# A change to a kernel

A Trainium2 kernel in raw Bass. Each change is traced through the code before it is run; then its result is given, and at the end why.

## The inputs

From the reference program:

~~~python
kernel_name = 'mk_decoder_postln_d2_seqx_r8_89e35b'
~~~

The reference program's inputs, by name, type and shape:

~~~text
x: float32 [32, 128, 128]
ctx_1024: float32 [32, 128, 128]
mask_BxS2_ff1: float32 [32, 128]
L0_attn_Wq: float32 [128, 128]
L0_attn_Wk: float32 [8, 128]
L0_attn_Wv: float32 [8, 128]
L0_xattn_Wq: float32 [128, 128]
L0_xattn_Wk: float32 [128, 128]
L0_xattn_Wv: float32 [128, 128]
L0_xattn_Wo: float32 [128, 128]
L0_ffn_wqkv: float32 [2, 128, 1536]
L0_ffn_q_scale: float32 [2, 64]
L0_ffn_k_scale: float32 [2, 64]
L0_ffn_wo: float32 [2, 512, 128]
L0_ffn_ln_g: float32 [2, 128]
L0_ffn_ln_b: float32 [2, 128]
L0_ffn_w1: float32 [2, 128, 682]
L0_ffn_b1: float32 [2, 682]
L0_ffn_w2: float32 [2, 341, 128]
L0_ffn_b2: float32 [2, 128]
L1_attn_W_kv_down: float32 [128, 128]
L1_attn_W_k_up: float32 [128, 128]
L1_attn_W_v_up: float32 [128, 128]
L1_attn_W_q: float32 [128, 128]
L1_attn_W_q_rope: float32 [128, 32]
L1_attn_W_k_rope: float32 [128, 32]
L1_attn_W_o: float32 [128, 128]
L1_xattn_wq: float32 [128, 128]
L1_xattn_wk: float32 [128, 128]
L1_xattn_wv: float32 [128, 128]
L1_xattn_ln_gamma: float32 [128]
L1_xattn_ln_beta: float32 [128]
L1_xattn_dense_w: float32 [128, 128]
L1_xattn_dense_b: float32 [128]
L1_ffn_in_proj_w: float32 [4, 384, 128]
L1_ffn_in_proj_b: float32 [4, 384]
L1_ffn_out_proj_w: float32 [4, 128, 128]
L1_ffn_out_proj_b: float32 [4, 128]
L1_ffn_ln1_w: float32 [4, 128]
L1_ffn_ln1_b: float32 [4, 128]
L1_ffn_lin1_w: float32 [4, 512, 128]
L1_ffn_lin1_b: float32 [4, 512]
L1_ffn_lin2_w: float32 [4, 128, 512]
L1_ffn_lin2_b: float32 [4, 128]
L1_ffn_ln2_w: float32 [4, 128]
L1_ffn_ln2_b: float32 [4, 128]
L1_ffn_gate_w: float32 [4, 128]
L1_ffn_gate_b: float32 [4]
~~~

## The kernel

This version passes the check below. Parts that the changes do not touch are left out, as marked.

~~~python
import numpy as np
import concourse.bass as bass
from concourse import mybir
F32 = mybir.dt.float32
F32R = mybir.dt.float32r
U32 = mybir.dt.uint32
BF16 = mybir.dt.bfloat16
ACT = mybir.ActivationFunctionType
ALU = mybir.AluOpType
AXX = mybir.AxisListType.X
B, S, D = 32, 128, 128
G = 4
NG = B // G
H, HD = 16, 8
HU = 4
NU = H // HU
LH, LD, WINDOW = 8, 64, 64
DEPTH = 2
HID = D * 4 * 2 // 3
HCH = [(0, 128), (128, 128), (256, HID - 256)]
RD = 32
E, DFF = 4, 512
# ... lines 23 to 28 stand in the diff
    a = ap.unsqueeze(dim)
    shape = list(a.shape)
    shape[dim] = n
    return a.broadcast_to(shape)
class Signal:
    def __init__(self, nc, name):
        self.name = name
        self.sem = nc.alloc_semaphore(name)
        self.base = CREDIT
    def __call__(self, n):
        return self.sem, n + self.base
class Signals:
    def __init__(self, nc):
        self.all = []
        self.hi_ready = self.new(nc, "hi_ready")
        self.lo_ready = self.new(nc, "lo_ready")
# ... lines 45 to 103 left out
        self.v_staged = self.new(nc, "v_staged")
        self.oe_ready = self.new(nc, "oe_ready")
        self.o_turned = self.new(nc, "o_turned")
        self.scored = self.new(nc, "scored")
        self.maxed = self.new(nc, "maxed")
        self.shifted = self.new(nc, "shifted")
        self.exped = self.new(nc, "exped")
        self.turned = self.new(nc, "turned")
        self.pt_ready = self.new(nc, "pt_ready")
        self.mixed = self.new(nc, "mixed")
        self.inverted = self.new(nc, "inverted")
        self.divided = self.new(nc, "divided")
        self.added = self.new(nc, "added")
        self.on_turned = self.new(nc, "on_turned")
        self.ot_ready = self.new(nc, "ot_ready")
        self.projected = self.new(nc, "projected")
# ... lines 120 to 132 left out
        self.spread = self.new(nc, "spread")
        self.vars = self.new(nc, "vars")
        self.rstd = self.new(nc, "rstd")
        self.nmean = self.new(nc, "nmean")
# ... lines 137 to 142 stand in the diff
    def new(self, nc, name):
        self.all.append(Signal(nc, name))
        return self.all[-1]
    def close(self, **counts):
        for signal in self.all:
            signal.base += counts.get(signal.name, 0)
def pipeline(eng, n, depth, step):
    head = (depth - 1) + (depth - 1) % 2
    for k in range(head):
        step(k, k % 2, [0 <= k - d < n for d in range(depth)])
    with eng.Fori(head // 2, n // 2) as i:
        for p in range(2):
# ... lines 155 to 160 stand in the diff
    place, at = {}, 0
    for name, n in parts:
        place[name] = (at, n)
        at += n
# ... lines 165 to 173 left out
WEIGHTS = ([("a_wq", D), ("a_wk", D), ("a_wv", D), ("x_wq", D), ("x_wk", D), ("x_wv", D), ("x_wo", D)]
           + [(f"f{d}_{n}", w) for d in range(DEPTH) for n, w in FFN]
           + [("m_down", D), ("m_q", 3 * D), ("m_k", 3 * D), ("m_v", D), ("m_o", D)]
           + [("y_wq", D), ("y_wkv", 2 * D), ("y_gamma", D), ("y_beta", D), ("y_dw", D), ("y_db", D),
              ("em", B)]
           + [("gate_w", E), ("gate_b", E)])
# ... lines 180 to 186 stand in the diff
        def _(pool):
            def stage(b, p):
                pool.wait_ge(*s.hi_ready(b + 1))
                pool.wait_ge(*s.lo_ready(b))
                if wide:
                    pool.tensor_tensor(m.LO[:, p], m.QKT[:, dyn(b, 1), :].rearrange("p a (t s) -> p (a t) s", t=4),
                                       m.HI[:, p], ALU.subtract).then_inc(s.lo_ready.sem, 1)
                else:
                    pool.tensor_tensor(m.LO[:, p, 0], m.QT[:, dyn(b * S, S)], m.HI[:, p, 0], ALU.subtract)
                    pool.tensor_tensor(m.LO[:, p, 2], m.KT[:, dyn(b * S, S)], m.HI[:, p, 2],
                                       ALU.subtract).then_inc(s.lo_ready.sem, 1)
                pool.wait_ge(*s.scored((b - 1) * NU))
                pool.wait_ge(*s.lo_ready(b + 1))
# ... lines 200 to 211 left out
            def step(k, p, on):
                if on[0]:
                    stage(k, p)
                if on[1] and not wide:
                    pool.wait_ge(*s.mixed((k - 2) * NU))
                    pool.tensor_copy(m.VS[:, 1 - p, :, 0:HD],
                                     m.V[:, dyn(k - 1, 1), :, :].rearrange("p a h d -> p (a h) d")
                                     ).then_inc(s.v_staged.sem, 1)
            pipeline(pool, B, 2, step)
        @block.tensor
        def _(pe):
            def mix(b, q, r):
                pe.wait_ge(*s.pt_ready(b * NU + r + 1))
                if r == 0:
                    pe.wait_ge(*s.v_staged(b + 1))
                    pe.wait_ge(*s.oe_ready(b))
                for j in range(HU):
                    last = pe.matmul(m.ps[6][32 * j:32 * j + 32, r * S:(r + 1) * S], m.VS[:, q, r * HU + j, :],
                                     m.PT[:, r % 2, j * S:(j + 1) * S], start=True, stop=True,
                                     skip_group_check=True)
                last.then_inc(s.mixed.sem, 1)
            def step(k, p, on):
                b, q = k - 1, 1 - p
                for r in range(NU):
                    if on[1]:
                        pe.wait_ge(*s.exped(b * NU + r + 1))
                        pe.wait_ge(*s.pt_ready(b * NU + r - 1))
# ... lines 239 to 242 left out
                    if on[0]:
                        pe.wait_ge(*s.staged(k + 1))
                        pe.wait_ge(*s.shifted(k * NU + r - NU + 1))
# ... lines 246 to 252 left out
                        last.then_inc(s.scored.sem, 1)
                    if w_out is not None and on[3] and r == 0:
                        pe.wait_ge(*s.divided(k - 2))
                        pe.transpose(m.ps[7][:, 0:S], m.ON[:, q, :], m.c("ident")).then_inc(s.on_turned.sem, 1)
                    if w_out is not None and on[3] and r == 1:
                        pe.wait_ge(*s.ot_ready(k - 2))
                        pe.matmul(m.ps[7][:, 0:D], m.OT[:, :], w_out, start=True,
                                  stop=True).then_inc(s.projected.sem, 1)
# ... lines 261 to 264 left out
                    if on[2] and r == 2:
                        pe.wait_ge(*s.oe_ready(k - 1))
                        pe.wait_ge(*(s.added if w_out is not None else s.divided)(k - 2))
# ... lines 268 to 270 left out
                        last.then_inc(s.o_turned.sem, 1)
            pipeline(pe, B, 4, step)
        @block.scalar
        def _(act):
            def evacuate(b, r):
                act.wait_ge(*s.turned(b * NU + r + 1))
                act.wait_ge(*s.mixed(b * NU + r - 1))
                act.activation(m.PT[:, r % 2, :], m.ps[4 + r % 2][:, :], ACT.Copy).then_inc(s.pt_ready.sem, 1)
            def exp(b, r):
                act.wait_ge(*s.shifted(b * NU + r + 1))
                act.activation(m.PR[:, r, :], m.PR[:, r, :], ACT.Exp, scale=scale).then_inc(s.exped.sem, 1)
            def step(k, p, on):
                for r in range(NU):
# ... lines 284 to 289 left out
                    if w_out is not None and on[3] and r == 0:
                        act.wait_ge(*s.on_turned(k - 2))
                        act.activation(m.OT[:, :], m.ps[7][:, 0:S], ACT.Copy).then_inc(s.ot_ready.sem, 1)
# ... lines 293 to 303 left out
        def _(dve):
# ... lines 305 to 315 left out
            def maximum(b, r):
                dve.wait_ge(*s.scored(b * NU + r + 1))
                dve.tensor_reduce(m.mx[:, r, :], m.ps[r][:, :].rearrange("p (j s) -> p j s", j=HU),
                                  AXX, ALU.max).then_inc(s.maxed.sem, 1)
# ... lines 320 to 335 left out
            def add(b, p):
# ... lines 337 to 343 left out
                dst = x if target == "x" else m.QT[:, dyn(b * S, S)]
# ... lines 345 to 367 left out
    s.close(hi_ready=B, lo_ready=B, staged=B, v_staged=B, scored=NU * B, maxed=NU * B, shifted=NU * B, exped=NU * B, turned=NU * B,
            pt_ready=NU * B, mixed=NU * B, oe_ready=B, o_turned=B, inverted=B, divided=B, added=B)
    if w_out is not None:
        s.close(on_turned=B, ot_ready=B, projected=B)
def ln_stats(dve, m, s, g, p, n, src, eps):
    for j in range(n):
        last = dve.bn_stats(m.st[:, p, j, :], src(j))
# ... lines 375 to 393 left out
        last = dve.tensor_scalar(dst(j), src(j), m.rv[:, p, j:j + 1], m.nm[:, p, j:j + 1], ALU.mult, ALU.add)
# ... lines 395 to 398 left out
def project(nc, m, s, *, ln, source, ctx, wq, wk, wv, bq=None, bk=None, bv=None, keep=False):
    v_at = 3 if ln else 1
    with nc.Block() as block:
        if ctx is not None:
            @block.sync
            def _(sp):
                def step(g, p, on):
                    sp.wait_ge(*s.v_done(g - 1))
                    sp.dma_start(m.CT[:, p, :], ctx[:, dyn(g * G * S, G * S)]).then_inc(s.ct_loaded[p].sem, 16)
                pipeline(sp, NG, 1, step)
# ... lines 409 to 431 left out
        def _(pe):
            def turn(g, p):
# ... lines 434 to 513 left out
    s.close(q_done=NG, k_done=NG, v_done=NG, q_ready=NG, k_ready=NG, v_ready=NG, xt_ready=NG)
    if source == "x":
        s.close(xn_ready=NG, x_turned=NG)
    if ln:
        s.close(stats=NG, means=NG, spread=NG, vars=NG, rstd=NG, nmean=NG, x_kept=NG)
    if keep:
        s.close(xt_kept=NG)
# ... lines 521 to 523 left out
def local_attention(nc, m, s, d):
    W = LH // 2
    wqkv, wo = m.w(f"f{d}_wqkv"), m.w(f"f{d}_wo")
    half = LD // 2
# ... lines 528 to 530 left out
        def _(dve):
            for i, (co, si, sc) in enumerate((("qcos", "qsin", "qs"), ("kcos", "ksin", "ks"))):
                sc = m.w(f"f{d}_{sc}")
                dve.tensor_tensor(fields.straight[:, i, :], m.c(co), sc, ALU.mult)
                dve.tensor_tensor(fields.swapped[:, i, 0:half], m.c(si)[:, 0:half], sc[:, half:LD], ALU.mult)
                dve.tensor_tensor(fields.swapped[:, i, half:LD], m.c(si)[:, half:LD], sc[:, 0:half],
                                  ALU.mult).then_inc(s.tables.sem, 1)
        @block.gpsimd
        def _(pool):
            pool.memset(fields.HT[:, :, 0:1], 0.0)
            pool.memset(fields.QZ[:, :, :], 0.0)
            pool.memset(fields.V[:, :, :, LD:LD + 1], 1.0)
    s.close(tables=2)
    with nc.Block() as block:
# ... lines 545 to 558 left out
            def step(k, p, on):
                if on[0]:
                    pool.wait_ge(*s.x_turned(k - 1))
                    pool.tensor_copy(fields.XS[:, p, :], m.X[:, dyn(k, 1), :].rearrange("p a d -> p (a d)")
                                     ).then_inc(s.xs_ready.sem, 1)
                if on[1]:
                    finish(0, k - 1, 1 - p, s.q_rot, s.q_ss, s.q_turned, s.q_norm)
                    finish(1, k - 1, 1 - p, s.k_rot, s.k_ss, s.k_turned, s.k_norm)
            pipeline(pool, B, 2, step)
        @block.tensor
        def _(pe):
# ... lines 570 to 572 left out
            def scores(b, u):
                pe.matmul(m.ps[4 + u][:, :], m.ident_bf[:, :], bcast(m.band_bf[:, :], 1, W),
                          start=True, stop=False, skip_group_check=True)
                for j in range(W):
                    h = u * W + j
                    last = pe.matmul(m.ps[4 + u][:, j * S:(j + 1) * S], fields.QZ[:, h, :],
                                     fields.KT[:, h // 2, :], start=False, stop=j == W - 1, skip_group_check=True)
                last.then_inc(s.scored.sem, 1)
# ... lines 581 to 615 left out
                    pe.transpose(m.ps[0][:, 0:S], fields.XS[:, p, :], m.c("ident")).then_inc(s.x_turned.sem, 1)
# ... lines 617 to 658 left out
        def _(act):
# ... lines 660 to 663 left out
            def exp(b, u):
                act.wait_ge(*s.shifted(2 * b + u + 1))
                act.activation(fields.PR[:, u, :], fields.PR[:, u, :], ACT.Exp, scale=8.0).then_inc(s.exped.sem, 1)
# ... lines 667 to 765 left out
    s.close(xs_ready=B, x_turned=B, ht_ready=B, q_done=B, k_done=B, v_done=B, q_sq=B, k_sq=B, q_rot=B, k_rot=B,
            q_ss=B, k_ss=B, q_norm=B, k_norm=B, q_turned=B, k_turned=B, q_ready=B, k_ready=B, v_ready=B,
            scored=2 * B, maxed=2 * B, shifted=2 * B, exped=2 * B, turned=2 * B, pt_ready=2 * B, mixed=2 * B,
            inverted=2 * B, divided=2 * B, on_turned=B, ot_ready=B, projected=B, added=B, floored=2 * B,
            powered=2 * B, parts_added=2 * B)
def gated_mlp(nc, m, s, d):
# ... lines 772 to 774 left out
    NC = len(HCH)
    with nc.Block() as block:
        @block.gpsimd
        def _(pool):
            def step(g, p, on):
                pool.wait_ge(*s.xn_ready(g - 1))
                pool.tensor_copy(f.XS[:, p], m.X[:, dyn(g * G, G), :]).then_inc(s.xs_ready.sem, 1)
                rstd_on(pool, m, s, g, p, G)
            pipeline(pool, NG, 1, step)
        @block.tensor
        def _(pe):
            def step(k, p, on):
                if on[2]:
                    pe.wait_ge(*s.gated((k - 1) * NC))
                    pe.wait_ge(*s.added(k - 2))
                    for j in range(G):
                        for c, (at, n) in enumerate(HCH):
                            last = pe.matmul(m.ps[7][:, j * D:(j + 1) * D], f.HH[0:n, p, c, j * S:(j + 1) * S],
                                             w2[0:n, c * D:(c + 1) * D], start=c == 0, stop=c == NC - 1,
                                             skip_group_check=True)
# ... lines 795 to 817 left out
        def _(act):
            def step(k, p, on):
# ... lines 820 to 826 left out
                if on[0]:
                    act.wait_ge(*s.x_turned(k + 1))
                    act.wait_ge(*s.a_done((k - 1) * NC))
                    act.activation(f.HT[:, p, :], m.ps[0][:, :], ACT.Identity, bias=lb,
                                   scale=lg).then_inc(s.xt_ready.sem, 1)
# ... lines 832 to 864 left out
    s.close(xs_ready=NG, biased=NG, stats=NG, means=NG, spread=NG, vars=NG, rstd=NG, nmean=NG, x_shifted=NG,
            shift_in=NG, xn_ready=NG, x_turned=NG, xt_ready=NG, g_done=NG * NC, a_done=NG * NC, gelued=NG * NC,
            gated=NG * NC, projected=NG, added=NG)
# ... lines 868 to 870 left out
        def _(pool):
            def step(k, p, on):
                if on[0] and add is not None:
                    pool.wait_ge(*s.xn_ready(k - 1))
                    pool.tensor_tensor(m.XN2[:, p], m.X[:, dyn(k * G, G), :], add[:, dyn(k * G, G), :],
                                       ALU.add).then_inc(s.summed.sem, 1)
                if on[1]:
                    rstd_on(pool, m, s, k - 1, 1 - p, G)
            pipeline(pool, NG, 2, step)
# ... lines 880 to 884 left out
            def step(k, p, on):
                if on[0]:
                    if add is not None:
                        dve.wait_ge(*s.summed(k + 1))
                    ln_stats(dve, m, s, k, p, G, tiles(k, p)[1], 1e-5)
                if on[1]:
                    x, src = tiles(k - 1, 1 - p)
                    ln_apply(dve, m, s, k - 1, 1 - p, G, src, x).then_inc(s.xn_ready.sem, 1)
# ... lines 893 to 895 left out
            def _(act):
                def step(g, p, on):
                    act.wait_ge(*s.xn_ready(g + 1))
                    act.activation(keep_to[:, dyn(g * G, G), :], m.X[:, dyn(g * G, G), :], ACT.Copy)
                pipeline(act, NG, 1, step)
        if out is not None:
            @block.sync
            def _(sp):
                def step(g, p, on):
                    sp.wait_ge(*s.xn_ready(g + 1))
                    sp.dma_start(out[dyn(g * G, G), :, :].rearrange("b s d -> s b d"),
                                 m.X[:, dyn(g * G, G), :]).then_inc(s.stored.sem, 16)
                pipeline(sp, NG, 1, step)
                sp.wait_ge(*s.stored(16 * NG))
    s.close(stats=NG, means=NG, spread=NG, vars=NG, rstd=NG, nmean=NG, xn_ready=NG)
    if add is not None:
        s.close(summed=NG)
def project_latent(nc, m, s):
# ... lines 914 to 917 left out
    with nc.Block() as block:
# ... lines 919 to 928 left out
            def step(k, p, on):
                if on[0]:
                    pool.wait_ge(*s.xn_ready(k))
                    pool.tensor_tensor(f.SUM[:, :, :], m.X[:, dyn(k * G, G), :], m.XR[:, dyn(k * G, G), :],
                                       ALU.add).then_inc(s.summed.sem, 1)
                    rstd_on(pool, m, s, k, p, G)
                if on[1]:
                    add_up(k - 1, 0)
                    add_up(k - 1, 1)
# ... lines 938 to 987 left out
        def _(dve):
            def rotate(g, which):
                for i in range(3):
                    dve.wait_ge(*s.unit_done(6 * g + 3 * which + i + 1))
                    dve.wait_ge(*s.rotated(4 * g - 2 + 2 * which))
                    dst = f.PART[:, which] if i == 0 else f.STR[:, which, i - 1]
# ... lines 994 to 1011 left out
    s.close(summed=NG, rotated=4 * NG, xn_ready=NG, x_kept=NG, c_done=NG, c_ready=NG, unit_done=6 * NG,
            unit_ready=6 * NG, v_done=NG, v_ready=NG, x_turned=NG, xt_ready=NG, stats=NG, means=NG, spread=NG,
            vars=NG, rstd=NG, nmean=NG)
# ... lines 1015 to 1021 left out
        def _(sp):
            def step(g, p, on):
                sp.wait_ge(*s.v_done(g - 1))
                sp.dma_start(f.CT[:, p, :], ctx[:, dyn(g * G * S, G * S)]).then_inc(s.ct_loaded[p].sem, 16)
            pipeline(sp, NG, 1, step)
# ... lines 1027 to 1065 left out
        def _(act):
            def step(k, p, on):
                act.wait_ge(*s.x_turned(k + 1))
                act.wait_ge(*s.q_done(k - 1))
                act.activation(f.XT[:, p, :], m.ps[p][:, :], ACT.Copy).then_inc(s.xt_ready.sem, 1)
                act.activation(m.X[:, dyn(k * G, G), :], f.XN[:, p], ACT.Copy).then_inc(s.x_kept.sem, 1)
            pipeline(act, NG, 1, step)
# ... lines 1073 to 1099 left out
    s.close(v_done=NG, k_done=NG, q_done=NG, norm2=NG, scaled=3 * NG, based=NG, xn_ready=NG, x_turned=NG,
            xt_ready=NG, x_kept=NG, **{n: NG for n in ("stats", "means", "spread", "vars", "rstd", "nmean", "stats2",
                                                       "means2", "spread2", "vars2", "rstd2", "nmean2")})
    for q in range(2):
        s.ct_loaded[q].base += 16 * (NG // 2)
def linear_attention(nc, m, s):
    N = D + H
# ... lines 1107 to 1116 left out
        def _(dve):
            dve.memset(f.V1[:, :, D:N], 1.0)
    with nc.Block() as block:
# ... lines 1120 to 1140 left out
        def _(pe):
            def step(k, p, on):
# ... lines 1143 to 1160 left out
                if on[2]:
# ... lines 1162 to 1164 left out
                    for e in range(HD):
                        at = e // 2 * 32
# ... lines 1167 to 1183 left out
        def _(act):
            def step(k, p, on):
                if on[2]:
                    act.wait_ge(*s.at_turned(k - 1))
                    act.wait_ge(*s.projected(k - 2))
                    act.activation(f.AF[:, :], m.ps[5][:, :], ACT.Copy).then_inc(s.att_ready.sem, 1)
                if on[0]:
                    act.wait_ge(*s.q_done(k + 1))
                    act.wait_ge(*s.at_done(k - 1))
                    act.activation(f.QT[:, p, :], m.ps[0][:, :], ACT.Copy).then_inc(s.q_ready.sem, 1)
            pipeline(act, NG, 3, step)
        @block.vector
        def _(dve):
            def group(area, g):
                return area[:, dyn(g * G * S, G * S)].rearrange("p (b d) -> p b d", b=G)
            def step(k, p, on):
# ... lines 1200 to 1205 left out
                if on[1]:
                    g = k - 1
                    dve.wait_ge(*s.at_done(g + 1))
                    at = [m.ps[3 + i][:, 0:n2 * N].rearrange("p (b n) -> p b n", b=n2) for i in range(2)]
# ... lines 1210 to 1217 left out
                                      bcast(m.c("block"), 1, G * H), ALU.mult).then_inc(s.zm_ready.sem, 1)
# ... lines 1219 to 1263 left out
        def _(pool):
            pool.memset(m.XR[:, :, :], 0.0)
        @block.tensor
        def _(pe):
            pe.wait_ge(*s.g_steps(2))
            pe.matmul(m.ps[0][b, 0:E], f.MEAN[:, :], m.w("gate_w"), start=True, stop=True).then_inc(s.g_done.sem, 1)
            pe.wait_ge(*s.g_rows(1))
            pe.matmul(m.ps[1][:, 0:B * E], m.c("ones")[b, :], f.ROWS[b].rearrange("p b e -> p (b e)"), start=True,
                      stop=True).then_inc(s.g_done.sem, 1)
        @block.scalar
        def _(act):
            act.wait_ge(*s.g_steps(5))
            act.activation(f.EX[b], f.SH[b], ACT.Exp).then_inc(s.exped.sem, 1)
# ... lines 1277 to 1311 left out
    s.close(g_steps=7, g_compared=5, g_rows=1, g_done=2, exped=1)
def expert_mlp(nc, m, s, w, e):
# ... lines 1314 to 1317 left out
    NC = DFF // D
# ... lines 1319 to 1321 left out
        def _(dve):
            dve.tensor_tensor(f.NB[:, :], w("n1b"), w("l2b"), ALU.add)
    with nc.Block() as block:
# ... lines 1325 to 1350 left out
        def _(pe):
            def step(k, p, on):
                q = 1 - p
                if on[2]:
# ... lines 1355 to 1357 left out
                    for j in range(G):
                        for c in range(NC):
                            last = pe.matmul(m.ps[5 + p][:, j * D:(j + 1) * D], HH[:, p, c, j * S:(j + 1) * S],
                                             w("l2")[:, c * D:(c + 1) * D], start=c == 0, stop=c == NC - 1,
                                             skip_group_check=True)
# ... lines 1363 to 1378 left out
        def _(act):
            def step(k, p, on):
                if on[1]:
                    g, q = k - 1, 1 - p
                    act.wait_ge(*s.projected(g - 1))
                    for c in range(NC):
                        act.wait_ge(*s.h_done(g * NC + c + 1))
                        act.activation(HH[:, q, c, :], m.ps[1 + c][:, :], ACT.Relu,
                                       bias=w("l1b")[:, c:c + 1]).then_inc(s.h_ready.sem, 1)
                if on[0]:
                    act.wait_ge(*s.x_turned(k + 1))
                    act.wait_ge(*s.h_done((k - 1) * NC))
                    act.activation(f.XT[:, p, :], m.ps[0][:, :], ACT.Identity, bias=w("n1bc"),
                                   scale=w("n1wc")).then_inc(s.xt_ready.sem, 1)
            pipeline(act, NG, 2, step)
        @block.vector
        def _(dve):
            def step(k, p, on):
# ... lines 1397 to 1405 left out
                if on[2]:
                    dve.wait_ge(*s.projected(g + 1))
# ... lines 1408 to 1425 left out
                if on[2]:
                    dve.wait_ge(*s.fin_scaled(g))
                    ln_apply(dve, m.second, s.second, g, p, G, lambda j: f.O[:, j, :],
                             lambda j: f.ON[:, j, :]).then_inc(s.norm2.sem, 1)
            pipeline(dve, NG, 4, step)
    s.close(h_done=NG * NC, h_ready=NG * NC, **{n: NG for n in (
        "summed", "xn_ready", "scaled", "based", "norm2", "fin_scaled", "fin_added", "fin_based", "projected",
        "x_turned", "xt_ready", "res_added", "stats", "means", "spread", "vars", "rstd", "nmean", "stats2",
        "means2", "spread2", "vars2", "rstd2", "nmean2")})
def carve(area, shapes):
    views, at = [], 0
# ... lines 1437 to 1459 left out
def program(nc, x, ctx_t, weights, experts, consts, out):
    m = Memory()
    sb = nc.alloc_sbuf_tensor
    m.W = sb("W", [128, WCOLS], F32)
    m.C = sb("C", [128, CCOLS], F32)
    m.X = sb("X", [S, B, D], F32)
    def c(name):
        at, n = CPLACE[name]
        return m.C[:, at:at + n]
    def w(name):
        at, n = WPLACE[name]
        return m.W[:, at:at + n]
# ... lines 1472 to 1475 left out
    TOK = B * S
    arena = sb("arena", [128, 4 * TOK + B * H * HD], F32)
    a0 = B * H * HD
    m.arena = arena
    m.V = arena[:, 0:a0].rearrange("p (b h d) -> p b h d", b=B, h=H)
    m.QT = arena[:, a0:a0 + TOK]
    m.KT = arena[:, a0 + TOK:a0 + 2 * TOK]
    m.XTA = arena[:, a0 + 2 * TOK:a0 + 3 * TOK]
# ... lines 1484 to 1500 stand in the diff
    m.XT = ring[:, 2048:3072].rearrange("p (a c) -> p a c", a=2)
    m.CT = ring[:, 3072:4096].rearrange("p (a c) -> p a c", a=2)
    m.local = local_buffers(arena[:, 0:2 * TOK + a0])
    m.mlp = mlp_buffers(arena[:, 0:2 * TOK + a0])
    m.mx = sb("mx", [128, 4, 4], F32)
    m.rs = sb("rs", [128, H], F32)
# ... lines 1507 to 1511 left out
    t.df, t.sm, t.cv, t.dd, t.ve, t.rv, t.nm = (sb(n + "2", [128, 2, 3 * G], F32)
                                                for n in ("df", "sm", "cv", "dd", "ve", "rv", "nm"))
    m.G = sb("gates", [128, B * E], F32)
    m.GW = sb("gate_work", [128, 64], F32)
# ... lines 1516 to 1522 stand in the diff
                                                                             "built"))
    with nc.Block() as block:
        @block.sync
        def _(sp):
            sp.dma_start(m.C[:, :], consts).then_inc(w_loaded, 16)
            sp.dma_start(m.X[:, :, :], x.rearrange("b s d -> s b d")).then_inc(x_loaded, 16)
            first = WPLACE["f0_wqkv"][0]
            sp.dma_start(m.W[:, 0:first], weights[:, 0:first]).then_inc(x_loaded, 16)
            sp.dma_start(m.W[:, first:WCOLS], weights[:, first:WCOLS]).then_inc(rest_loaded, 16)
            sp.wait_ge(x_loaded, 32)
        @block.gpsimd
        def _(pool):
            for sig in s.all:
                pool.sem_inc(sig.sem, CREDIT)
        @block.vector
# ... lines 1538 to 1552 stand in the diff
        def _(sp):
            sp.wait_ge(rest_loaded, 16)
    for d in range(DEPTH):
        local_attention(nc, m, s, d)
        gated_mlp(nc, m, s, d)
    with nc.Block() as block:
        @block.sync
# ... lines 1560 to 1566 stand in the diff
        with nc.Block() as block:
            @block.sync
            def _(sp):
                if e + 1 < E:
                    sp.dma_start(m.EW[:, (e + 1) % 2, :], experts[e + 1]).then_inc(e_loaded[(e + 1) % 2], 16)
                sp.wait_ge(e_loaded[e % 2], 16 * (e // 2 + 1))
        def we(name):
            at, n = EPLACE[name]
            return m.EW[:, e % 2, at:at + n]
        project(nc, m, s, ln=e == 0, source="x" if e == 0 else "xt", ctx=None, wq=we("wq"), wk=we("wk"), wv=we("wv"),
# ... lines 1577 to 1583 stand in the diff
    f = np.float32
    t = {n: np.zeros((128, k), f) for n, k in CONSTS}
    p = np.arange(128)
    t["ident"][p, p] = 1
    t["ones"][:] = 1
# ... lines 1589 to 1600 left out
    half = np.arange(0, LD, 2, dtype=f)
    freqs = p[:, None].astype(f) * (f(1.0) / f(10000.0) ** (half / f(LD)))[None]
    base = (half + f(0.4 * LD)) / f(1.4 * LD)
# ... lines 1604 to 1615 left out
    for par in range(2):
# ... lines 1617 to 1621 left out
    return np.concatenate([t[n] for n, _ in CONSTS], 1)
def pack_weights(a):
    def rep(v):
        return np.broadcast_to(np.asarray(v).reshape(1, -1), (128, np.asarray(v).size))
    def pad(v, rows=128):
# ... lines 1627 to 1632 stand in the diff
        none = np.zeros((D, 32), np.float32)
        part = [heads[:, i:i + 32] for i in range(0, D, 32)]
        partner = np.concatenate([rope[:, RD // 2:], rope[:, :RD // 2]], 1)
# ... lines 1636 to 1644 stand in the diff
        "m_k": latent(a["L1_attn_W_k_up"], a["L1_attn_W_k_rope"]), "m_v": a["L1_attn_W_v_up"],
        "m_o": a["L1_attn_W_o"],
        "y_wq": a["L1_xattn_wq"], "y_wkv": np.concatenate([a["L1_xattn_wk"], a["L1_xattn_wv"]], 1),
        "y_gamma": rep(a["L1_xattn_ln_gamma"]), "y_beta": rep(a["L1_xattn_ln_beta"]),
        "y_dw": a["L1_xattn_dense_w"].reshape(H, HD, D).transpose(1, 0, 2).reshape(D, D), "y_db": rep(a["L1_xattn_dense_b"]),
# ... lines 1650 to 1652 left out
    for d in range(DEPTH):
        b1 = a["L0_ffn_b1"][d]
        cols = []
        for half in (0, HID):
            for at, n in HCH:
                cols.append(pad(b1[half + at:half + at + n].reshape(n, 1)))
        w.update({
            f"f{d}_wqkv": a["L0_ffn_wqkv"][d], f"f{d}_qs": rep(a["L0_ffn_q_scale"][d]),
            f"f{d}_ks": rep(a["L0_ffn_k_scale"][d]), f"f{d}_wo": rows_to_chunks(a["L0_ffn_wo"][d]),
            f"f{d}_lg": a["L0_ffn_ln_g"][d].reshape(D, 1), f"f{d}_lb": a["L0_ffn_ln_b"][d].reshape(D, 1),
            f"f{d}_w1": a["L0_ffn_w1"][d], f"f{d}_b1": np.concatenate(cols, 1),
            f"f{d}_w2": rows_to_chunks(pad(a["L0_ffn_w2"][d], 384)), f"f{d}_b2": rep(a["L0_ffn_b2"][d]),
        })
# ... lines 1666 to 1673 stand in the diff
            f"e{e}_l1": a["L1_ffn_lin1_w"][e].T, f"e{e}_l1b": a["L1_ffn_lin1_b"][e].reshape(DFF // D, D).T,
            f"e{e}_l2": rows_to_chunks(a["L1_ffn_lin2_w"][e].T), f"e{e}_l2b": rep(a["L1_ffn_lin2_b"][e]),
            f"e{e}_n2w": rep(a["L1_ffn_ln2_w"][e]), f"e{e}_n2b": rep(a["L1_ffn_ln2_b"][e]),
        })
    experts = np.stack([np.concatenate([w[f"e{e}_{n}"] for n, _ in EXPERT], 1) for e in range(E)])
    return np.ascontiguousarray(np.concatenate([w[n] for n, _ in WEIGHTS], 1)), experts
# ... lines 1680 to 1697 left out
~~~

## The check

Each version is built for the chip and then run in the instruction-level simulator with its race detector on. The run must end, and the outputs must be finite and agree with the reference within bounds. A version can fail by a data race, a semaphore race, a deadlock, NaN or inf, wrong values, a read of memory that it has not written, or a refusal by the build. The simulator fills memory that was never written with NaN and refuses most reads of bytes that still belong to an earlier tile.

## Change 1, to the kernel above

~~~diff
--- before.py
+++ after.py
@@ -23,6 +23,8 @@
 NEG = -1.0e30
 HIGH_BITS = 0xFFFFF000
 CREDIT = 8
+RING = 6
+PAIR = 2 * S
 class Memory:
     pass
 def bcast(ap, dim, n):
@@ -137,6 +139,14 @@
         self.summed = self.new(nc, "summed")
         self.stored = self.new(nc, "stored")
         self.ct_loaded = [self.new(nc, "ct_loaded0"), self.new(nc, "ct_loaded1")]
+        self.m_split = self.new(nc, "m_split")
+        self.m_rest = self.new(nc, "m_rest")
+        self.m_turned = self.new(nc, "m_turned")
+        self.m_ready = self.new(nc, "m_ready")
+        self.logits = self.new(nc, "logits")
+        self.stacked = [self.new(nc, f"stacked{i}") for i in range(RING // 2)]
+        self.m_stacked = [self.new(nc, f"m_stacked{i}") for i in range(2)]
+        self.preset = self.new(nc, "preset")
         self.second = Memory()
         self.second.stats, self.second.means, self.second.spread = self.stats2, self.means2, self.spread2
         self.second.vars, self.second.rstd, self.second.nmean = self.vars2, self.rstd2, self.nmean2
@@ -155,6 +165,25 @@
             step(i * 2 + p, p, [True] * depth)
     for k in range(n, n + depth - 1):
         step(k, k % 2, [0 <= k - d < n for d in range(depth)])
+def rounds(eng, n, depth, unroll, step):
+    head = depth - 1 + (n - depth + 1) % unroll
+    off = head % unroll
+    for k in range(head):
+        step(k // unroll, k % unroll, [0 <= k - d < n for d in range(depth)])
+    with eng.Fori(head // unroll, (n - off) // unroll) as i:
+        for p in range(unroll):
+            step(i, p + off, [True] * depth)
+    for k in range(n, n + depth - 1):
+        step(k // unroll, k % unroll, [0 <= k - d < n for d in range(depth)])
+class Item:
+    def __init__(self, i, q, lag):
+        turn, self.at = divmod(q - lag, RING)
+        self.round = i + turn
+        self.b = self.round * RING + self.at
+        self.chunk = self.round * (RING // 2) + self.at // 2
+        self.slot = self.at // 2
+        self.half = slice(self.at % 2 * S, (self.at % 2 + 1) * S)
+        self.par = self.at % 2
 def dyn(start, size):
     return slice(start, start + size) if isinstance(start, int) else bass.ds(start, size)
 def columns(parts):
@@ -180,7 +209,240 @@
 CPLACE, CCOLS = columns(CONSTS)
 WPLACE, WCOLS = columns(WEIGHTS)
 EPLACE, ECOLS = columns(EXPERT)
-def attention(nc, m, s, *, causal, scale, wide, w_out, target):
+def preset_stacks(nc, m, s):
+    ones = m.ring[0:96, 0:PAIR]
+    with nc.Block() as block:
+        @block.vector
+        def _(dve):
+            dve.memset(ones, -1.0)
+            dve.memset(m.stack[:, 3072:6144].bitcast(F32), 0.0).then_inc(s.preset.sem, 1)
+        @block.gpsimd
+        def _(pool):
+            pool.memset(m.stack[:, 0:3072].bitcast(F32), 0.0)
+        @block.sync
+        def _(sp):
+            sp.wait_ge(*s.preset(1))
+            sp.dma_start(m.Kd[15:128:16].bitcast(F32), ones).then_inc(s.preset.sem, 16)
+            sp.wait_ge(*s.preset(17))
+    s.close(preset=17)
+def upto(n):
+    return min(n, B) if isinstance(n, int) else n
+def attention(nc, m, s, *, causal, scale, w_out, target):
+    LAG_S, LAG_M, LAG_T, LAG_MIX, LAG_O, LAG_W, LAG_X = 3, 4, 5, 6, 7, 8, 9
+    DEPTH_A = LAG_X + 1
+    NC = B // 2
+    CHUNK = 7 * 16
+    def stacked(t):
+        return s.stacked[t.slot].sem, (t.round + 1) * CHUNK + s.stacked[t.slot].base
+    def maxima_stacked(t, back=0):
+        return s.m_stacked[t.par].sem, (t.round * (RING // 2) + t.slot + 1 - back) * 16 + s.m_stacked[t.par].base
+    with nc.Block() as block:
+        @block.sync
+        def _(sp):
+            def load(t):
+                sp.wait_ge(*s.lo_ready(t.chunk + 1))
+                sp.wait_ge(*s.logits(t.chunk * 4 - 8))
+                hi, lo = m.SHI[:, t.slot], m.SLO[:, t.slot]
+                done = s.stacked[t.slot].sem
+                for part, (q, k) in enumerate(((hi, hi), (lo, hi), (hi, lo))):
+                    sp.dma_start(m.Qd[part:128:4, t.slot].bitcast(F32), q[:, 0, :]).then_inc(done, 16)
+                    sp.dma_start(m.Kd[part:128:4, t.slot].bitcast(F32), k[:, 1, :]).then_inc(done, 16)
+                sp.dma_start(m.Qd[15:128:16, t.slot].bitcast(F32), m.Z[:, :]).then_inc(done, 16)
+            def step(i, q, on):
+                if on[LAG_M]:
+                    t = Item(i, q, LAG_M)
+                    sp.wait_ge(*s.m_ready(t.b + 1))
+                    sp.dma_start(m.Qd[15:128:16, t.slot, :, t.half].bitcast(F32),
+                                 m.MS[:, t.par, :]).then_inc(s.m_stacked[t.par].sem, 16)
+                if on[1] and q % 2 == 1:
+                    load(Item(i, q, 1))
+            rounds(sp, B, DEPTH_A, RING, step)
+        @block.gpsimd
+        def _(pool):
+            def step(i, q, on):
+                if on[LAG_M]:
+                    t = Item(i, q, LAG_M)
+                    pool.wait_ge(*s.m_split(t.b + 1))
+                    parts = m.M[:, t.par, 0:32].rearrange("p (j a r) -> p j a r", j=HU, a=2)
+                    pool.tensor_tensor(parts[:, :, 1, :], m.mxs[:, t.par], parts[:, :, 0, :],
+                                       ALU.subtract).then_inc(s.m_rest.sem, 1)
+                if on[0] and q % 2 == 0:
+                    t = Item(i, q, 0)
+                    pool.wait_ge(*s.hi_ready(t.chunk + 1))
+                    pool.tensor_tensor(m.SLO[:, t.slot], m.QK[:, :, dyn(t.chunk * PAIR, PAIR)], m.SHI[:, t.slot],
+                                       ALU.subtract).then_inc(s.lo_ready.sem, 1)
+                if on[LAG_T]:
+                    t = Item(i, q, LAG_T)
+                    pool.wait_ge(*s.mixed(t.b - 1))
+                    pool.tensor_copy(m.VS[:, t.par, :, 0:HD], m.V[:, dyn(t.b, 1), :, :].rearrange("p a h d -> p (a h) d")
+                                     ).then_inc(s.v_staged.sem, 1)
+            rounds(pool, B, DEPTH_A, RING, step)
+        @block.tensor
+        def _(pe):
+            def scores(t):
+                pe.wait_ge(*stacked(t))
+                pe.wait_ge(*s.maxed(2 * t.b))
+                if causal:
+                    for j in range(HU):
+                        pe.matmul(m.ps[j][:, :], m.ident_bf[:, :], bcast(m.causal_bf[:, :], 1, NU), start=True,
+                                  stop=False, skip_group_check=True)
+                for r in range(NU):
+                    for j in range(HU):
+                        rows = slice(32 * j, 32 * j + 32)
+                        last = pe.matmul(m.ps[j][:, r * S:(r + 1) * S], m.Qd[rows, t.slot, r, t.half],
+                                         m.Kd[rows, t.slot, r, t.half], start=not causal, stop=True,
+                                         skip_group_check=True)
+                last.then_inc(s.scored.sem, 1)
+            def logits(t, u):
+                if u == 0:
+                    pe.wait_ge(*maxima_stacked(t))
+                pe.wait_ge(*s.exped(2 * t.b + u))
+                if causal:
+                    for a in range(2):
+                        pe.matmul(m.ps[4 + a][:, :], m.causal_bf[:, :], bcast(m.ident_bf[:, :], 1, NU),
+                                  start=True, stop=False, skip_group_check=True)
+                for r in range(NU):
+                    for a in range(2):
+                        rows = slice(32 * (2 * u + a), 32 * (2 * u + a) + 32)
+                        last = pe.matmul(m.ps[4 + a][:, r * S:(r + 1) * S], m.Kd[rows, t.slot, r, t.half],
+                                         m.Qd[rows, t.slot, r, t.half], start=not causal, stop=True,
+                                         skip_group_check=True)
+                last.then_inc(s.logits.sem, 1)
+            def step(i, q, on):
+                if on[LAG_S]:
+                    scores(Item(i, q, LAG_S))
+                if w_out is not None and on[LAG_W]:
+                    t = Item(i, q, LAG_W)
+                    pe.wait_ge(*s.divided(t.b + 1))
+                    pe.wait_ge(*s.oe_ready(upto(t.b + 2)))
+                    pe.wait_ge(*s.ot_ready(t.b))
+                    pe.transpose(m.ps[6][:, S:2 * S], m.ON[:, t.par, :], m.c("ident")).then_inc(s.on_turned.sem, 1)
+                if on[LAG_M]:
+                    t = Item(i, q, LAG_M)
+                    pe.wait_ge(*s.m_rest(t.b + 1))
+                    pe.wait_ge(*s.oe_ready(t.b - 2))
+                    pe.wait_ge(*s.m_ready(t.b))
+                    pe.transpose(m.ps[6][:, 0:S], m.M[:, t.par, :], m.c("ident")).then_inc(s.m_turned.sem, 1)
+                if on[LAG_O]:
+                    t = Item(i, q, LAG_O)
+                    pe.wait_ge(*s.oe_ready(t.b + 1))
+                    pe.wait_ge(*s.divided(t.b))
+                    if w_out is not None:
+                        pe.wait_ge(*s.added(t.b - 1))
+                    for r in range(NU):
+                        last = pe.transpose(m.ps[7][:, r * S:(r + 1) * S], m.OE[:, r * S:(r + 1) * S], m.c("ident"))
+                    last.then_inc(s.o_turned.sem, 1)
+                if on[LAG_T]:
+                    logits(Item(i, q, LAG_T), 0)
+                if on[LAG_MIX]:
+                    t = Item(i, q, LAG_MIX)
+                    pe.wait_ge(*s.exped(2 * t.b + 2))
+                    pe.wait_ge(*s.v_staged(t.b + 1))
+                    pe.wait_ge(*s.oe_ready(t.b))
+                    pe.wait_ge(*s.m_ready(upto(t.b + 3)))
+                    if w_out is not None:
+                        pe.wait_ge(*s.ot_ready(t.b - 1))
+                    for r in range(NU):
+                        for j in range(HU):
+                            last = pe.matmul(m.ps[6][32 * j:32 * j + 32, r * S:(r + 1) * S],
+                                             m.VS[:, t.par, r * HU + j, :],
+                                             m.PTS[:, t.par, j // 2, j % 2, r * S:(r + 1) * S], start=True,
+                                             stop=True, skip_group_check=True)
+                    last.then_inc(s.mixed.sem, 1)
+                if on[LAG_T]:
+                    logits(Item(i, q, LAG_T), 1)
+                if w_out is not None and on[LAG_W]:
+                    t = Item(i, q, LAG_W)
+                    pe.wait_ge(*s.ot_ready(t.b + 1))
+                    pe.wait_ge(*s.divided(upto(t.b + 2)))
+                    pe.matmul(m.ps[7][:, 0:D], m.OT[:, :], w_out, start=True, stop=True).then_inc(s.projected.sem, 1)
+            rounds(pe, B, DEPTH_A, RING, step)
+        @block.scalar
+        def _(act):
+            def exp(t, u):
+                act.wait_ge(*s.logits(2 * t.b + u + 1))
+                if u == 0:
+                    act.wait_ge(*s.mixed(t.b - 1))
+                act.activation(m.PTS[:, t.par, u], m.banks[:, 4:6, :], ACT.Exp, scale=scale).then_inc(s.exped.sem, 1)
+            def step(i, q, on):
+                if on[LAG_M]:
+                    t = Item(i, q, LAG_M)
+                    act.wait_ge(*s.m_turned(t.b + 1))
+                    act.wait_ge(*maxima_stacked(t, 1))
+                    act.activation(m.MS[:, t.par, :], m.ps[6][0:32, 0:S], ACT.Copy).then_inc(s.m_ready.sem, 1)
+                if w_out is not None and on[LAG_W]:
+                    t = Item(i, q, LAG_W)
+                    act.wait_ge(*s.on_turned(t.b + 1))
+                    act.wait_ge(*s.projected(t.b))
+                    act.activation(m.OT[:, :], m.ps[6][:, S:2 * S], ACT.Copy).then_inc(s.ot_ready.sem, 1)
+                if on[LAG_T]:
+                    exp(Item(i, q, LAG_T), 0)
+                if on[LAG_MIX]:
+                    t = Item(i, q, LAG_MIX)
+                    act.wait_ge(*s.mixed(t.b + 1))
+                    act.wait_ge(*s.o_turned(t.b))
+                    act.activation(m.OE[:, :], m.ps[6][:, :], ACT.Copy).then_inc(s.oe_ready.sem, 1)
+                if on[LAG_T]:
+                    exp(Item(i, q, LAG_T), 1)
+            rounds(act, B, DEPTH_A, RING, step)
+        @block.vector
+        def _(dve):
+            o = m.ps[7].rearrange("p (h d) -> p h d", h=H)
+            def maximum(t, u):
+                dve.wait_ge(*s.scored(t.b + 1))
+                if u == 0:
+                    dve.wait_ge(*s.m_rest(t.b - 1))
+                dve.tensor_reduce(m.mxs[:, t.par, 2 * u:2 * u + 2, :],
+                                  m.banks[:, 2 * u:2 * u + 2, :].rearrange("p j (r s) -> p j r s", r=NU), AXX,
+                                  ALU.max).then_inc(s.maxed.sem, 1)
+            def step(i, q, on):
+                if on[LAG_M]:
+                    t = Item(i, q, LAG_M)
+                    dve.wait_ge(*s.maxed(2 * t.b + 2))
+                    dve.wait_ge(*s.m_turned(t.b - 1))
+                    dve.tensor_scalar(m.M[:, t.par, 0:32].rearrange("p (j a r) -> p j a r", j=HU, a=2)[:, :, 0, :]
+                                      .bitcast(U32), m.mxs[:, t.par].bitcast(U32), HIGH_BITS, None,
+                                      ALU.bitwise_and).then_inc(s.m_split.sem, 1)
+                if on[LAG_X]:
+                    t = Item(i, q, LAG_X)
+                    x = m.X[:, dyn(t.b, 1), :].rearrange("p a d -> p (a d)")
+                    if w_out is not None:
+                        dve.wait_ge(*s.projected(t.b + 1))
+                        new = m.ps[7][:, 0:D]
+                    else:
+                        dve.wait_ge(*s.divided(t.b + 1))
+                        new = m.ON[:, t.par, :]
+                    dst = x if target == "x" else m.QT[:, dyn(t.b * S, S)]
+                    dve.tensor_tensor(dst, new, x, ALU.add).then_inc(s.added.sem, 1)
+                if on[0] and q % 2 == 0:
+                    t = Item(i, q, 0)
+                    dve.wait_ge(s.stacked[t.slot].sem, t.round * CHUNK + s.stacked[t.slot].base)
+                    dve.tensor_scalar(m.SHI[:, t.slot].bitcast(U32),
+                                      m.QK[:, :, dyn(t.chunk * PAIR, PAIR)].bitcast(U32), HIGH_BITS, None,
+                                      ALU.bitwise_and).then_inc(s.hi_ready.sem, 1)
+                if on[LAG_S]:
+                    maximum(Item(i, q, LAG_S), 0)
+                if on[LAG_O]:
+                    t = Item(i, q, LAG_O)
+                    dve.wait_ge(*s.o_turned(t.b + 1))
+                    dve.reciprocal(m.rs[:, :], o[:, :, HD]).then_inc(s.inverted.sem, 1)
+                    dve.wait_ge(*s.inverted(t.b + 1))
+                    if w_out is not None:
+                        dve.wait_ge(*s.on_turned(t.b - 1))
+                    dve.tensor_tensor(m.ON[:, t.par, :].rearrange("p (h d) -> p h d", h=H), o[:, :, 0:HD],
+                                      bcast(m.rs[:, :], 2, HD), ALU.mult).then_inc(s.divided.sem, 1)
+                if on[LAG_S]:
+                    maximum(Item(i, q, LAG_S), 1)
+            rounds(dve, B, DEPTH_A, RING, step)
+    s.close(hi_ready=NC, lo_ready=NC, v_staged=B, scored=B, maxed=2 * B, m_split=B, m_rest=B, m_turned=B,
+            m_ready=B, logits=2 * B, exped=2 * B, mixed=B, oe_ready=B, o_turned=B, inverted=B, divided=B, added=B)
+    for slot in range(RING // 2):
+        s.stacked[slot].base += CHUNK * len(range(slot, NC, RING // 2))
+    for par in range(2):
+        s.m_stacked[par].base += 16 * (B // 2)
+    if w_out is not None:
+        s.close(on_turned=B, ot_ready=B, projected=B)
+def wide_attention(nc, m, s, *, causal, scale, wide, w_out, target):
     kmask = m.c("kmask_wide") if wide else m.c("kmask")
     with nc.Block() as block:
         @block.gpsimd
@@ -1484,17 +1746,28 @@
     m.XR = arena[:, a0 + 3 * TOK:a0 + 4 * TOK].rearrange("p (b d) -> p b d", b=B)
     m.QKT = arena[:, a0:a0 + 4 * TOK].rearrange("p (b c) -> p b c", b=B)
     m.Y = m.QT.rearrange("p (b d) -> p b d", b=B)
-    ring = sb("ring", [128, 7040], F32)
+    ring = sb("ring", [128, 8064], F32)
     m.ring = ring
     m.HI = ring[:, 0:1024].rearrange("p (a t s) -> p a t s", a=2, t=4)
     m.LO = ring[:, 1024:2048].rearrange("p (a t s) -> p a t s", a=2, t=4)
-    m.QS = sb("QS", [128, 2, 2, NU, S], F32R)
-    m.KM = sb("KM", [128, 2, 2, 2, HU, S], F32R)
+    stack = sb("stack", [128, 6 * 2 * NU * S], F32R)
+    m.stack = stack
+    m.QS = stack[:, 0:2048].rearrange("p (a t r s) -> p a t r s", a=2, t=2, r=NU)
+    m.KM = stack[:, 2048:6144].rearrange("p (a i t j s) -> p a i t j s", a=2, i=2, t=2, j=HU)
+    m.Qd, m.Kd = (stack[:, at:at + 3072].rearrange("p (c r s) -> p c r s", c=RING // 2, r=NU) for at in (0, 3072))
+    m.SHI = ring[:, 0:1536].rearrange("p (a t s) -> p a t s", a=3, t=2)
+    m.SLO = ring[:, 1536:3072].rearrange("p (a t s) -> p a t s", a=3, t=2)
+    m.PTS = ring[:, 3072:7168].rearrange("p (a u j s) -> p a u j s", a=2, u=2, j=2)
+    m.QK = arena[:, a0:a0 + 2 * TOK].rearrange("p (t n) -> p t n", t=2)
+    m.Z = sb("zeros", [32, PAIR], F32)
+    m.M = sb("maxima", [128, 2, 128], F32)
+    m.MS = sb("maxima_t", [32, 2, S], F32)
+    m.mxs = sb("mxs", [128, 2, HU, NU], F32)
     m.PR = ring[:, 3072:5120].rearrange("p (a c) -> p a c", a=4)
     m.PT = ring[:, 5120:6144].rearrange("p (a c) -> p a c", a=2)
-    m.ON = ring[:, 6144:6400].rearrange("p (a c) -> p a c", a=2)
-    m.OT = ring[:, 6400:6528]
-    m.OE = ring[:, 6528:7040]
+    m.ON = ring[:, 7168:7424].rearrange("p (a c) -> p a c", a=2)
+    m.OT = ring[:, 7424:7552]
+    m.OE = ring[:, 7552:8064]
     m.VS = sb("VS", [128, 2, H, 32], F32)
     m.XN = ring[:, 0:1024].rearrange("p (a b d) -> p a b d", a=2, b=G)
     m.XN2 = ring[:, 1024:2048].rearrange("p (a b d) -> p a b d", a=2, b=G)
@@ -1516,7 +1789,8 @@
     m.ident_bf = sb("ident_bf", [128, 128], BF16)
     m.causal_bf = sb("causal_bf", [128, 128], BF16)
     m.band_bf = sb("band_bf", [128, 128], BF16)
-    m.ps = [nc.alloc_psum_tensor(f"bank{i}", [128, 512], F32) for i in range(8)]
+    m.banks = nc.alloc_psum_tensor("banks", [128, 8, 512], F32)
+    m.ps = [m.banks[:, i, :] for i in range(8)]
     s = Signals(nc)
     e_loaded = [nc.alloc_semaphore(f"expert_loaded{q}") for q in range(2)]
     x_loaded, w_loaded, rest_loaded, built = (nc.alloc_semaphore(n) for n in ("x_loaded", "w_loaded", "rest_loaded",
@@ -1538,15 +1812,18 @@
         def _(dve):
             dve.memset(m.VS[:, :, :, HD + 1:32], 0.0)
             dve.memset(m.VS[:, :, :, HD:HD + 1], 1.0)
+            dve.memset(m.Z[:, :], 0.0)
+            dve.memset(m.M[:, :, :], 0.0)
             dve.wait_ge(w_loaded, 16)
             dve.tensor_copy(m.ident_bf[:, :], m.c("ident"))
             dve.tensor_copy(m.causal_bf[:, :], m.c("causal"))
             dve.tensor_copy(m.band_bf[:, :], m.c("band")).then_inc(built, 1)
     r8 = float(HD) ** -0.5
+    preset_stacks(nc, m, s)
     project(nc, m, s, ln=False, source="x", ctx=None, wq=w("a_wq"), wk=w("a_wk"), wv=w("a_wv"))
-    attention(nc, m, s, causal=False, scale=r8, wide=False, w_out=None, target="x")
+    attention(nc, m, s, causal=False, scale=r8, w_out=None, target="x")
     project(nc, m, s, ln=True, source="x", ctx=ctx_t, wq=w("x_wq"), wk=w("x_wk"), wv=w("x_wv"))
-    attention(nc, m, s, causal=True, scale=r8, wide=False, w_out=w("x_wo"), target="x")
+    attention(nc, m, s, causal=True, scale=r8, w_out=w("x_wo"), target="x")
     normalize(nc, m, s, keep_to=m.XR)
     with nc.Block() as block:
         @block.sync
@@ -1560,7 +1837,8 @@
         def _(sp):
             sp.dma_start(m.EW[:, 0, :], experts[0]).then_inc(e_loaded[0], 16)
     project_latent(nc, m, s)
-    attention(nc, m, s, causal=True, scale=float(HD + RD) ** -0.5, wide=True, w_out=w("m_o"), target="x")
+    wide_attention(nc, m, s, causal=True, scale=float(HD + RD) ** -0.5, wide=True, w_out=w("m_o"), target="x")
+    preset_stacks(nc, m, s)
     project_linear(nc, m, s, ctx_t)
     linear_attention(nc, m, s)
     for e in range(E):
@@ -1577,7 +1855,7 @@
                 bq=we("bq"), bk=we("bk"), bv=we("bv"), keep=e == 0)
         if e == 0:
             gates(nc, m, s)
-        attention(nc, m, s, causal=False, scale=r8, wide=False, w_out=we("ow"), target="y")
+        attention(nc, m, s, causal=False, scale=r8, w_out=we("ow"), target="y")
         expert_mlp(nc, m, s, we, e)
     normalize(nc, m, s, add=m.XR, out=out)
 def shape_tables():
@@ -1627,6 +1905,8 @@
         z = np.zeros((rows, v.shape[1]), np.float32)
         z[:v.shape[0]] = v
         return z
+    place = np.arange(D)
+    place = (place % 4 * HU + place // 32) * HD + place // 4 % HD
     def rows_to_chunks(v):
         return v.reshape(-1, 128, v.shape[1]).transpose(1, 0, 2).reshape(128, -1)
     def latent(heads, rope):
@@ -1636,9 +1916,9 @@
         return np.concatenate([none, partner, none, partner, part[0], rope, part[1], rope,
                                part[2], rope, part[3], rope], 1)
     w = {
-        "a_wq": a["L0_attn_Wq"].T, "a_wk": np.tile(a["L0_attn_Wk"].T, (1, H)),
+        "a_wq": a["L0_attn_Wq"].T[:, place], "a_wk": np.tile(a["L0_attn_Wk"].T, (1, H))[:, place],
         "a_wv": np.tile(a["L0_attn_Wv"].T, (1, H)),
-        "x_wq": a["L0_xattn_Wq"].T, "x_wk": a["L0_xattn_Wk"].T, "x_wv": a["L0_xattn_Wv"].T,
+        "x_wq": a["L0_xattn_Wq"].T[:, place], "x_wk": a["L0_xattn_Wk"].T[:, place], "x_wv": a["L0_xattn_Wv"].T,
         "x_wo": a["L0_xattn_Wo"].T,
         "m_down": a["L1_attn_W_kv_down"],
         "m_q": latent(a["L1_attn_W_q"], a["L1_attn_W_q_rope"]),
@@ -1666,8 +1946,8 @@
     for e in range(E):
         iw, ib = a["L1_ffn_in_proj_w"][e], a["L1_ffn_in_proj_b"][e]
         w.update({
-            f"e{e}_wq": iw[0:D].T, f"e{e}_wk": iw[D:2 * D].T, f"e{e}_wv": iw[2 * D:].T,
-            f"e{e}_bq": ib[0:D].reshape(D, 1), f"e{e}_bk": ib[D:2 * D].reshape(D, 1), f"e{e}_bv": rep(ib[2 * D:]),
+            f"e{e}_wq": iw[0:D].T[:, place], f"e{e}_wk": iw[D:2 * D].T[:, place], f"e{e}_wv": iw[2 * D:].T,
+            f"e{e}_bq": ib[0:D][place].reshape(D, 1), f"e{e}_bk": ib[D:2 * D][place].reshape(D, 1), f"e{e}_bv": rep(ib[2 * D:]),
             f"e{e}_ow": a["L1_ffn_out_proj_w"][e].T, f"e{e}_ob": rep(a["L1_ffn_out_proj_b"][e]),
             f"e{e}_n1w": rep(a["L1_ffn_ln1_w"][e]), f"e{e}_n1b": rep(a["L1_ffn_ln1_b"][e]),
             f"e{e}_n1wc": a["L1_ffn_ln1_w"][e].reshape(D, 1), f"e{e}_n1bc": a["L1_ffn_ln1_b"][e].reshape(D, 1),
~~~

### Trace

**Step 1. Hunks in order.**
- `RING = 6`, `PAIR = 256`: new constants.
- `Signals`: adds m_split, m_rest, m_turned, m_ready, logits, stacked[3], m_stacked[2], preset. All go through `self.new`.
- `rounds`, `Item`: unroll by 6, with lags.
- `preset_stacks`: Qd, Kd, ring[0:96, 0:256], semaphore preset.
- New `attention`: banks 0-3 scores, 4-5 transposed logits, 6 maxima/ON/mix, 7 output. The old one becomes `wide_attention`.
- Memory: ring 7040→8064; QS and KM become views of `stack`; adds Z, M, MS, mxs; ON, OT, OE move.
- PSUM: one `banks` tensor with `ps[i]` slices.
- Startup memsets Z and M; calls change; `preset_stacks` runs twice.
- Host: Q/K columns and biases permuted by `place`.

**Step 2. Loop bounds.** With n=32, depth=10: head = 9 + 23%6 = 14, off = 2. `Fori(2, 5)` runs i=2,3,4 with q=2..7, so k=14..31. The tail is k=32..40. `Item(4, 7, 1)`: divmod(6,6)=(1,0), b=30. `Item(2, 2, 9)`: divmod(-7,6)=(-2,5), b=0·6+5=5=14-9. Parity of q equals parity of k. Every item is visited once.

**Step 3. Layout.** Is the permutation consistent? Source partition d goes to DMA destination (i=d//4, r=d%4), row 4i+part, so block j=d//32 and element (d//4)%8. `place` gives head r*4+j and that element, and mixing reads `VS[:, par, r*HU + j]`. They match, biases included. Maxima column j*8+a*4+r arrives at row 15+16(2j+a): 32j+15 for high, 32j+31 for low. Kd there is -1; its loads touch residues 0,1,2 mod 4 only. The other residue-3 rows are zero in both stacks. During scores, Qd's rows are zeroed by the Z copy.

**Step 4. Preset.** VectorE fills ones, then Kd, and increments 1; its queue is FIFO. SP waits 1, copies 96×256 = 8×3×4×256 elements, waits 17. Credits come from `for sig in s.all`. Wide attention destroys the stacks, and the second call restores them before the experts. Z, and M's columns from 32 on, keep their startup contents.

**Step 5. Stack ring.** Load of chunk c waits `logits(4c - 8)`. For c=3 that is 4: items 0 and 1 with two increments each, exactly slot 0's last readers. Seven copies add 112, and scores wait `(round+1)*112`. The DMA page of the Trainium skill says an intermediate count proves nothing about shared in-flight copies; here only the full sum admits a reader. VectorE waits `round*112` before rewriting SHI, and that round's copies cannot start until its own hi_ready and lo_ready, so no other increment meets that wait. SLO inherits this through hi_ready. Slot 0 has chunks 0,3,...,15: six, as `close` counts.

**Step 6. Maxima.** Item b=0: scores, maxed 2, split, rest, transpose, MS copy, DMA. That chain follows `scored`, so row 15 is not overwritten under its reader. Rewriting MS waits the previous same-parity DMA; M waits `m_turned(b-1)`; mxs waits `m_rest(b-1)`. m_stacked for b=2 is (0·3+1+1)·16=32. Each closes at two buffers.

**Step 7. Bank 6.** At step k PE issues the ON transpose (k-8), the M transpose (k-4), then mix (k-6). Can the M transpose write while ScalarE reads OT from the same bank? PE has no ot_ready(k-7) wait between them. ScalarE, however, reaches OT only after `m_turned(t.b + 1)` for item k-4, which is that transpose's completion. Past k=35 no M transpose exists. Mix then waits `m_ready(k-3)` and `ot_ready(k-7)`, covering both reads. The next step's transposes wait oe_ready(k-5), item k-6. At k=36, `upto(33)` gives 32.

**Step 8. Banks 0-5 and 7.** Scores wait `maxed(2b)`; logits wait `exped(2b+u)`. Output transposes wait `divided(b)` and `added(b-1)` (k=16: b=9, added 8, item 7, projected at k=15). Projection waits divided(b+2). Row tiles: within one batch each score tile j owns bank j, and each logit tile owns bank 4+a; u=0 and u=1 are separated by an exp wait. Causal full-row mask matmuls precede the row tiles into the same bank without a wait. The Trainium skill speaks of different row tiles of one mode, and does not say more for this transition.

**Step 9. Accumulation and mask.** Causal: mask opens the bank with start, and later pieces add. Non-causal: every piece starts, and each column block is written once, so clearing bits loses nothing. Transposed mask is causal.T @ I, the right orientation. High and low parts keep about 12 bits each, so copying them bitwise into F32R is exact.

**Step 10. Cycles.** Middle step k: scores(k-3) need step k-1 maxima; logits(k-5) need the DMA of step k-1; mix(k-6) needs step k-1 exps; added item k-9 needs step k-1 projection. ScalarE's exp 0 follows logits 0, OE follows mix, and exp 1 follows logits 1, matching PE order. SP's load at k waits logits of items to k-6. Every wait points backward or earlier in the step. Head waits are covered by credit 8, the lowest being logits(-8)=0.

**Step 11. Other buffers.** PTS waits `mixed(b-1)`, VS the same, ON waits `on_turned(b-1)`, OT waits `projected(b)`, OE waits `o_turned(b)`. For target "y", QT is overwritten at k=b+9, long after its chunk was split; scored and divided chain it.

**Step 12. Legality.** GpSimd touches SBUF only. Two-bank ScalarE and VectorE reads are within 4K elements; matmul outputs stay inside one bank. DMAs step partitions in dim 0 only on each side, though shapes differ ([128,256] into [32,4,256]); whether the builder accepts this is not printed.

**Step 13. Space.** Growth is 4096+1024+1024+1024+128 = 7296 bytes per partition. Visible tensors (X 16384, arena 81920, ring 32256, stack 24576, VS 4096, plus weights) are large, and CONSTS and some allocations are left out. The total cannot be formed; it is a real residual risk.

**Step 14. Weighing.** No printed line gives a fault. The riskiest new access is ScalarE's OT read of bank 6 beside the M transpose, closed by `act.wait_ge(*s.m_turned(t.b + 1))` earlier on its queue. Remaining doubt is a build refusal over space or DMA shapes. The forecast is a pass.

Verdict before the run: it passes the check (chance of passing: 77 in 100).

### Result

The version failed with a data race.

~~~text
PsumBankConflict: PSUM bank conflict (core 0): PE WRITE(banks) and the earlier DVE READ(banks) both use PSUM bank 7, partitions 0-31, and nothing orders them: the earlier instruction is DVE instruction #536 and engine PE is only synchronized with DVE instructions through #535.
Prior Instruction I-6893 : DVE TensorTensor wait:S[projected]>=39 out=[dt.float32@X_set+3840:[[4096, 128], [1, 128]]] in=[dt.float32@banks_set+3584:[[4096, 128], [1, 128]], dt.float32@X_set+3840:[[4096, 128], [1, 128]]] op=AluOpType.add  update:S[added]++1
Current Instruction I-5999 :  PE Matmult wait:S[divided]>=72 out=[dt.float32@banks_set+3584:[[4096, 128], [1, 128]]] in=[dt.float32@W_set+768:[[9740, 128], [1, 128]], dt.float32@ring_set+7424:[[8064, 128], [1, 128]]] start_tensor_calc=True stop_tensor_calc=True tile_size=(128, 128) tile_position=(0, 0)  update:S[projected]++1
~~~

## Trying a fix

The message sets PE's output projection, `wait:S[divided]>=72`, against VectorE's residual add, `wait:S[projected]>=39`, in bank 7. This is the second attention: `divided` starts at 8 + 32 = 40, `projected` at 8. So the add is item 30 and the projection is item 31, at k=39. VectorE's add reads `m.ps[7][:, 0:D]` of item k-9 while PE projects item k-8 there. Until k=38 the output transposes, through `pe.wait_ge(*s.added(t.b - 1))` with t.b=k-7, cover that read. At k=39 `on[LAG_O]` is false, and `s.divided(upto(t.b + 2))` does not cover item 30's add. The new projection lines set this off. A repair can make the projection itself wait for `added(t.b)`, since no transpose exists in that step. Bank 6's tail has its own `ot_ready` and `oe_ready` waits.

~~~diff
--- before.py
+++ after.py
@@ -356,4 +356,5 @@
                     pe.wait_ge(*s.ot_ready(t.b + 1))
                     pe.wait_ge(*s.divided(upto(t.b + 2)))
+                    pe.wait_ge(*s.added(t.b))
                     pe.matmul(m.ps[7][:, 0:D], m.OT[:, :], w_out, start=True, stop=True).then_inc(s.projected.sem, 1)
             rounds(pe, B, DEPTH_A, RING, step)
~~~

The wait puts item 31's projection after item 30's add. Where an output transpose runs in the same step, it already waits for the same count, k-8, so no new cycle arises there. At k=39 the add needs only `projected(31)`, signalled at k=38. No space or count changes. What remains is a fault in the third form, non-causal with an output weight, or in value bounds that the stop hid; both look less likely than a pass. Chance of passing: 85 in 100.

The patched version passed the check.

The passing run confirms the missing order at the tail and clears the third form of `attention`; it was not run on a chip. The patch cures the fault, is redundant before k=39, and gives up nothing the change could keep. "No transpose exists in that step" is false: at k=39 `on[LAG_W]` still issues the transpose of `m.ON` into bank 6. The output transposes of `on[LAG_O]`, with their `added` wait, are gone.

## Why change 1 failed

A PE write and a VectorE read of one PSUM bank must be ordered where they share a 32-partition quadrant, as these two do; the PSUM page of the Trainium skill has such an overlap raise `PSUM_COLLISION` and give wrong data, so a chip's results could be wrong if the two coincided. They could be wrong without an overlap too: if item 31's projection landed first, the add for item 30 would read item 31's values. In middle steps a second wait protected the add: `divided(upto(t.b + 2))` counts a division queued behind it. The cap makes that item 31's division, from step 38, before the add.

The trace in hindsight. Step 8 went wrong. It cleared bank 7 with "Output transposes wait `divided(b)` and `added(b-1)`" and "Projection waits divided(b+2)", with k=16 as its only worked step. It assumed that these waits hold to the end of the loop, and dropped the `upto` that stands in the line.

Step 7 had run the cap at k=36 for bank 6, but no step of the trace ran it for bank 7. The tail `for k in range(n, n + depth - 1)` with `[0 <= k - d < n for d in range(depth)]` gives the flags to try: at k=39 `LAG_W` and `LAG_X` alone select work, and each wait left on PE has to be held against the add.

Step 10's finding that waits point backward argues against deadlock and says nothing of this missing order. Step 14 therefore ranked the wrong access as riskiest, and its "No printed line gives a fault" is false: the projection's waits and the tail loop are both printed. The loop bounds of step 2 (head 14, off 2) and the growth of 7296 bytes in step 13 hold.

To carry over. When a software-pipelined loop guards a PSUM bank through a neighbouring stage's wait or a capped count such as `upto`, run every tail step with the stage flags off and ask which wait still covers the last reader.
